# A change to a kernel

A Trainium2 kernel in raw Bass. Each change is traced through the code before it is run; then its result is given, and at the end why.

## The inputs

From the reference program:

~~~python
kernel_name = 'mk_gnn_preln_d2_gnn_r8_4a5d30'
~~~

The reference program's inputs, by name, type and shape:

~~~text
x: float32 [6250, 256]
src: int32 [106250]
dst: int32 [106250]
edge_attr_4: float32 [106250, 4]
edge_attr_8: float32 [106250, 8]
node_vec1: float32 [6250, 1]
L0_gnn_W_sc0: float32 [64, 64]
L0_gnn_W_sc1: float32 [64, 64]
L0_gnn_W_lin1_0: float32 [64, 64]
L0_gnn_W_lin1_1: float32 [64, 64]
L0_gnn_fc_w0: float32 [8, 64]
L0_gnn_fc_w1: float32 [64, 256]
L0_gnn_W_lin2_0: float32 [128, 64]
L0_gnn_W_lin2_1: float32 [128, 64]
L1_gnn_W0: float32 [256, 256]
L1_gnn_al0: float32 [4, 64]
L1_gnn_ar0: float32 [4, 64]
L1_gnn_b0: float32 [256]
L1_gnn_W1: float32 [256, 256]
L1_gnn_al1: float32 [4, 64]
L1_gnn_ar1: float32 [4, 64]
L1_gnn_b1: float32 [256]
~~~

## The kernel

This version passes the check below. Parts that the changes do not touch are left out, as marked.

~~~python
from contextlib import ExitStack
import concourse.bass as bass
from concourse import mybir
F32 = mybir.dt.float32
I32 = mybir.dt.int32
ACT = mybir.ActivationFunctionType
ALU = mybir.AluOpType
AX = mybir.AxisListType
P = 128
N = 6250
E = 106250
D = 256
MUL = 64
HEADS = 4
HF = D // HEADS
NBAS = 8
RN = 64
G = 8
# ... lines 19 to 22 left out
NW = 128
NB = 4
TW = NW // NB
PB = 2 * P
NPB = 2 * -(-(N + NW) // (2 * PB))
NC = NPB * PB
NT = NC // P
SPARE = NC - NW
QV = 3
VP = -(-(NG + NC // TW + 12) // QV)
VT = QV * VP
QT = VT // 4
REAL = NPB - 1
MIN_QUADS, MAX_QUADS = -(-NG // 4), -(-(NG + N // TW) // 4)
TR = G * HEADS
LANES = HEADS * (G + 1)
SCRATCH = 9476
ZW = D + 2 * HEADS
# ... lines 41 to 51 left out
def allocate(nc, ctx, io):
    m = Mem()
    m.io = io
# ... lines 55 to 57 left out
    def dram(name, shape, dt=F32):
        return nc.dram_tensor(name, shape, dt, kind="Internal").ap()
    m.h_rows = dram("h_rows", (NC, D))
    m.x_skip = dram("x_skip", (NC, D))
    m.x1_rows = dram("x1_rows", (NC, D))
    m.hT = [dram(f"hT{l}", (NPB, P, 2 * PB)) for l in range(2)]
    m.z_rows = [dram(f"z_rows{l}", (NC, ZW)) for l in range(2)]
# ... lines 65 to 69 left out
    m.nodes = sb("nodes", [P, 5 * NC])
# ... lines 71 to 83 left out
    m.cols = sb("cols", [P, TW])
    m.fc0 = sb("fc0_sb", [2 * NBAS, P])
    m.fc1 = sb("fc1_sb", [P, 4 * MUL])
    m.lin1 = sb("lin1_sb", [P, 2, 4 * MUL])
    m.lin2 = sb("lin2_sb", [P, 2, MUL])
    m.wz = [sb(f"wz{l}", [P, 2, ZW]) for l in range(2)]
    m.bias = [sb(f"bias{l}", [P, 2]) for l in range(2)]
    m.headsel = sb("headsel", [HEADS, 2, P])
    m.eps = sb("eps", [P, 1])
    m.lane_sel = sb("lane_sel", [LANES, P + HEADS])
    m.fac_mask = sb("fac_mask", [LANES, 3])
    m.perm = sb("perm", [LANES, 2 * LANES])
    m.lane_low = sb("lane_low", [LANES, 1])
    return m
def table_group(m, v):
    return m.tab[0:1, bass.ds(v, 1)]
def table_base(m, v):
    return m.tab[0:1, bass.ds(v + (VT + 1), 1)]
def load_group(eng, m, v):
    return eng.value_load(table_group(m, v), min_val=0, max_val=NG - 1)
def load_base(eng, m, v):
    return eng.value_load(table_base(m, v), min_val=0, max_val=SPARE)
def load_columns(eng, m, v):
    return eng.value_load(m.tab[0:1, bass.ds(v + (2 * VT + 1), 1)], min_val=0, max_val=NW)
def load_block(eng, m, quad):
    return eng.value_load(m.tab[0:1, bass.ds(quad + (3 * VT + 1), 1)], min_val=0, max_val=NPB - 1)
def load_rest(eng, m, last_quad):
    first = eng.value_load(m.tab[0:1, bass.ds(last_quad + (3 * VT + 1 + QT), 1)], min_val=0, max_val=REAL - 1)
    lead = eng.value_load(m.tab[0:1, bass.ds(last_quad + (3 * VT + 1 + 2 * QT), 1)], min_val=1, max_val=MAX_QUADS)
    return first, lead
def load_last_quad(eng, m):
# ... lines 115 to 122 stand in the diff
    return t[n * PB:(n + 1) * PB, :].rearrange("(p t) d -> p (t d)", t=2)
def rows_of(t, n):
    return t[bass.ds(n * PB, PB), :].rearrange("(t p) d -> p t d", p=P)
def tile(a, w=D):
    return a[:, 0:2 * w].rearrange("p (t d) -> p t d", t=2)
def chunks(a, c=2):
    return a.rearrange("p (c n) -> p c n", c=c)
def front_stage(nc, m):
    io = m.io
    V = nc.vector
    with ExitStack() as ctx:
        def sem(name):
            return m.sems.enter_context(nc.semaphore("fr_" + name))
        def ps(name):
            return ctx.enter_context(nc.psum_tensor("fr_" + name, [P, 512], F32))
        areas = [[m.nodes, 4 * NC, 5 * NC], [m.scratch, 0, SCRATCH]]
        def part(parts, width, dt=F32):
            area = next(a for a in areas if a[1] + width <= a[2])
            a = area[0][0:parts, area[1]:area[1] + width]
# ... lines 142 to 148 stand in the diff
        b.stat = [part(P, 12) for _ in range(2)]
        b.mv = [part(P, 4) for _ in range(4)]
        b.sd = [part(P, 2) for _ in range(4)]
        b.rs = [part(P, 2) for _ in range(4)]
        b.nm = [part(P, 1) for _ in range(4)]
        b.rz = [part(P, 4) for _ in range(4)]
        ends = part(1, 2 * NG, I32)
        first_i = part(1, NTILES, I32)
        last_i = part(1, NTILES, I32)
        first_f = part(1, NB * NG)
        spans = part(1, NB * NG)
        widest, wide, wins, ones_row, incl = [part(1, NG) for _ in range(5)]
        span, span7, span5 = [part(1, NG, I32) for _ in range(3)]
        rows3 = part(1, 3 * NG)
        total = part(1, 2, I32)
        ones_lhs = part(1, P)
        vcol = part(VP, QV)
        gcols = part(VP, NG)
        wide_area = part(P, 3 * QV * NG)
        hit, hit2 = wide_area[0:VP, 0:QV * NG], wide_area[0:VP, QV * NG:3 * QV * NG]
        wT = wide_area[:, 0:2 * D]
        step = part(VP, 7 * QV)
        step_i = part(VP, 3 * QV, I32)
        iota_i = part(P, 3, I32)
        quarter = part(P, 2)
        wide_cols = part(P, NW)
        line = part(NG, GE + 2, I32)
        flags = part(NG, (G + 1) * (P + 1))
        whole = part(NG, 2 * G)
        runs = part(NG, 2 * LANES)
        final_i = part(1, QT, I32)
        final = part(1, QT)
        quad_ones = part(1, QT)
        done_by = part(1, QT + 1)
        att_col = part(P, 8)
        head_of = part(P, 2 * HEADS)
        att_sel = part(P, 8 * HEADS)
        ps_rows, ps_first = ps("rows"), ps("first")
        pT = [ps(f"pT{u}") for u in range(2)]
        pO = [[ps(f"pO{u}{t}") for t in range(2)] for u in range(2)]
        x_in = [sem(f"x_in{r}") for r in range(X_SEMS)]
        st_skip = [sem(f"st_skip{r}") for r in range(X_SEMS)]
        st_blank = sem("st_blank")
        st_rows = [sem(f"st_rows{r}") for r in range(ROW_SLOTS)]
        (s_bn, s_mv, s_sd, s_rs, s_nm, s_rz, s_h, s_h_pool, s_pT, s_hT, s_pO, s_rows, s_skip) = [
            sem(n) for n in ("bn", "mv", "sd", "rs", "nm", "rz", "h", "h_pool", "pT", "hT", "pO", "rows", "skip")]
        (s_ends, s_edges, s_dstrows, s_lin1, s_nvec, s_w, s_zero, s_blank, s_ident, s_iota, s_lanes, s_heads, s_sel, s_dve, s_pairs,
         s_first, s_places, s_bc, s_tab, s_tabback, s_flags, s_attT, s_att_wT, s_att, s_att_out) = [
            sem(n) for n in ("ends", "edges", "dstrows", "lin1", "nvec", "weights", "zeroed", "blank", "ident", "iota", "lanes",
                             "heads", "sel", "dve", "pairs", "first", "places", "rows_broadcast", "table_stored", "table_loaded",
                             "flags_stored", "attT", "att_wT", "att", "att_out")]
        WEIGHTS = 2 + 2 + 3 + 6 + 6
        marks = {}
        block = ctx.enter_context(nc.Block())
# ... lines 203 to 212 stand in the diff
                rows_at = [io["dst_line"][k * GE:(NG + k) * GE].rearrange("(g j) -> g j", j=GE) for k in range(2)]
                sp.dma_start(line[:, 0:GE], rows_at[0]).then_inc(s_dstrows, 16)
                sp.dma_start(line[:, GE:GE + 2], rows_at[1][:, 0:2]).then_inc(s_dstrows, 16)
            def table_out():
                sp.wait_ge(s_dve, TABLE_DONE)
                for k in range(3):
                    sp.dma_start(m.steps_i[k, :].rearrange("(v q) -> v q", q=QV),
                                 step_i[:, k * QV:(k + 1) * QV]).then_inc(s_tab, 16)
                sp.dma_start(m.steps_f[0, :].rearrange("(v q) -> v q", q=QV),
                             step[:, 6 * QV:7 * QV]).then_inc(s_tab, 16)
            def table_in():
                sp.wait_ge(s_tab, 4 * 16)
                sp.dma_start(m.tab[:, 0:VT], m.steps_i[0:1, :]).then_inc(s_tabback, 16)
                sp.dma_start(m.tab[:, VT + 1:2 * VT + 1], m.steps_i[1:2, :]).then_inc(s_tabback, 16)
                sp.dma_start(m.tab[:, 2 * VT + 1:3 * VT + 1], m.steps_i[2:3, :]).then_inc(s_tabback, 16)
                sp.dma_start(m.minus_base[:, :], m.steps_f[0, :].partition_broadcast(P)).then_inc(s_tabback, 16)
            def flags_out():
                sp.wait_ge(s_dve, FLAGS_DONE)
                sp.dma_start(m.tile_flags.rearrange("g e j -> g (e j)"), flags).then_inc(s_flags, 16)
                sp.dma_start(m.run_flags, runs).then_inc(s_flags, 16)
            def attention_columns(l, name, k):
                for c in range(2):
                    here = slice(c * P, c * P + P)
                    at = 4 * l + 2 * k + c
                    weight(att_col[:, at:at + 1], io[f"{name}{l}"][here].rearrange("(p o) -> p o", o=1))
            def between(n):
                lo, hi = slice(0, MUL), slice(MUL, 2 * MUL)
                if n == 0:
                    line_rows()
                elif n == 1:
                    weight(m.fc0[0:NBAS, 0:RN], io["fc_w0"])
                    weight(m.fc0[NBAS:2 * NBAS, RN:2 * RN], io["fc_w0"])
                elif n == 2:
                    weight(m.fc1[0:RN, :], io["fc_w1"])
                    weight(m.fc1[RN:2 * RN, :], io["fc_w1"])
                elif n == 3:
                    weight(m.lin2[lo, 0, :], io["W_lin2_0"][hi, :])
                    weight(m.lin2[hi, 0, :], io["W_lin2_0"][lo, :])
                elif n == 4:
                    weight(m.lin2[:, 1, :], io["W_lin2_1"])
                    weight(m.bias[0][:, :], io["b0_t"])
                elif n in (5, 6):
                    l = n - 5
                    weight(m.wz[l][:, :, 0:D], io[f"W{l}"].rearrange("(c p) n -> p c n", p=P))
                elif n == 7:
                    table_out()
                elif n in (8, 9):
                    attention_columns(n - 8, "al", 0)
                elif n == 10:
                    table_in()
                elif n in (11, 12):
                    attention_columns(n - 11, "ar", 1)
                elif n == 13:
                    weight(m.bias[1][:, :], io["b1_t"])
                elif n == 14:
                    flags_out()
                elif n == 18:
                    sp.dma_start(m.src[:, :], io["src_t"]).then_inc(s_edges, 16)
                elif n == 19:
                    sp.dma_start(m.dst[:, :], io["dst_t"]).then_inc(s_edges, 16)
                elif n == 17:
                    sp.wait_ge(s_blank, 2)
                    for rows in (m.h_rows, m.x_skip):
                        sp.dma_start(pairs_of(rows, BLOCKS), m.nodes[:, 0:PAIRS]).then_inc(st_blank, 16)
                elif n == 20:
                    sp.dma_start(m.sh[:, :], io["sh_t"]).then_inc(s_edges, 16)
            def store(n):
                sp.wait_ge(s_rows, 2 * n + 2)
# ... lines 281 to 288 stand in the diff
            load(2)
            load(3)
# ... lines 291 to 300 stand in the diff
            sp.wait_ge(s_tabback, 64)
            sp.wait_ge(s_flags, 32)
            sp.wait_ge(s_edges, 48)
            sp.wait_ge(st_blank, 32)
            for r in range(ROW_SLOTS):
                sp.wait_ge(st_rows[r], 16 * len(range(r, BLOCKS, ROW_SLOTS)))
            for r in range(X_SEMS):
                sp.wait_ge(st_skip[r], 16 * len(range(r, BLOCKS, X_SEMS)))
        @block.gpsimd
        def _(pool):
            def counters():
                nc.gpsimd.iota(iota_i[:, 0:1], [[0, 1]], base=0, channel_multiplier=1)
                nc.gpsimd.iota(m.cols[:], [[1, TW]], base=0, channel_multiplier=0, allow_small_or_imprecise_dtypes=True)
                nc.gpsimd.iota(wide_cols, [[1, NW]], base=0, channel_multiplier=0, allow_small_or_imprecise_dtypes=True)
                nc.gpsimd.iota(gcols, [[1, NG]], base=0, channel_multiplier=0, allow_small_or_imprecise_dtypes=True)
                nc.gpsimd.iota(vcol, [[1, QV]], base=0, channel_multiplier=QV,
                               allow_small_or_imprecise_dtypes=True).then_inc(s_iota, 1)
                nc.gpsimd.memset(runs, LOW)
                nc.gpsimd.memset(flags, 0.0).then_inc(s_iota, 1)
            def lanes():
                nc.gpsimd.iota(m.drop[:], [[-1, TW]], base=0, channel_multiplier=1, allow_small_or_imprecise_dtypes=True)
                nc.gpsimd.memset(m.perm[:], 0.0)
                nc.gpsimd.memset(m.lane_sel[:], 0.0)
                nc.gpsimd.memset(m.fac_mask[:], 0.0)
                nc.gpsimd.memset(m.headsel[:], 0.0).then_inc(s_lanes, 1)
                pool.wait_ge(s_lanes, 1)
                sel = m.headsel[:, :, :].rearrange("h c (a f) -> h (c a) f", a=2)
                nc.gpsimd.affine_select(out=sel, in_=sel, compare_op=ALU.not_equal, fill=1.0, base=0,
                                        pattern=[[-1, HEADS], [0, HF]], channel_multiplier=1)
                fwd, bwd = [m.perm[:, k * LANES:(k + 1) * LANES].rearrange("r (h e) -> r h e", h=HEADS) for k in range(2)]
                for entries, lane, tiles in ((fwd[:, :, 1:G + 1], 0, G), (fwd[:, :, 0], G, 0),
# ... lines 332 to 337 left out
                half = m.fac_mask[:, 0:2]
                nc.gpsimd.affine_select(out=spread, in_=spread, compare_op=ALU.not_equal, fill=1.0, base=0,
                                        pattern=[[-EACH, 2], [0, HF]], channel_multiplier=1)
                nc.gpsimd.affine_select(out=half, in_=half, compare_op=ALU.is_ge, fill=LOW, base=0,
                                        pattern=[[-2 * EACH, 2]], channel_multiplier=1).then_inc(s_lanes, 1)
                pool.wait_ge(s_lanes, 2)
                nc.gpsimd.affine_select(out=spread, in_=spread, compare_op=ALU.not_equal, fill=1.0, base=-2 * EACH,
                                        pattern=[[-EACH, 2], [0, HF]], channel_multiplier=1)
                nc.gpsimd.affine_select(out=half, in_=half, compare_op=ALU.is_ge, fill=LOW, base=2 * EACH - 1,
                                        pattern=[[2 * EACH, 2]], channel_multiplier=-1)
                nc.gpsimd.affine_select(out=m.lane_sel[:, P:], in_=m.lane_sel[:, P:], compare_op=ALU.not_equal,
                                        fill=1.0, base=0, pattern=[[-EACH, HEADS]], channel_multiplier=1).then_inc(s_lanes, 1)
            def heads():
                nc.gpsimd.memset(head_of, 0.0).then_inc(s_heads, 1)
                pool.wait_ge(s_heads, 1)
                for half in range(2):
                    for c in range(2):
                        at = c * HEADS + 2 * c + half
                        ins = nc.gpsimd.memset(head_of[half * MUL:half * MUL + MUL, at:at + 1], 1.0)
                    ins.then_inc(s_heads, 1)
                    pool.wait_ge(s_heads, half + 2)
            def attention():
                pool.wait_ge(s_w, 16 * WEIGHTS)
                nc.gpsimd.tensor_tensor(
                    att_sel.rearrange("p (a c h) -> p a c h", a=4, c=2),
                    att_col.rearrange("p (a c o) -> p a c o", a=4, o=1).broadcast_to([P, 4, 2, HEADS]),
                    head_of.rearrange("p (o c h) -> p o c h", o=1, c=2).broadcast_to([P, 4, 2, HEADS]),
                    ALU.mult).then_inc(s_sel, 1)
            def zero(n):
                ins = nc.gpsimd.memset(m.nodes[:, n * 4 * PB:(n + 1) * 4 * PB], 0.0)
                if n == 0:
# ... lines 369 to 375 stand in the diff
                    pool.wait_ge(s_pT, n - 1)
                mean = b.mv[r][:, 2:3]
                nc.gpsimd.tensor_scalar(h[:, 0:MUL], x[:, 0:MUL], mean, 0.0, ALU.subtract, ALU.max)
                nc.gpsimd.tensor_scalar(h[:, MUL:D].rearrange("p (c v) -> p c v", c=3),
                                        x[:, MUL:D].rearrange("p (v c) -> p c v", c=3), mean, 0.0,
                                        ALU.subtract, ALU.max).then_inc(s_h_pool, 1)
            nc.gpsimd.memset(m.ident[:], 0.0).then_inc(s_blank, 1)
            pool.wait_ge(s_blank, 1)
            nc.gpsimd.affine_select(out=m.ident[:], in_=m.ident[:], compare_op=ALU.not_equal, fill=1.0, base=0,
                                    pattern=[[-1, P]], channel_multiplier=1).then_inc(s_ident, 1)
            counters()
            for n in range(BLOCKS):
                hidden(n)
                if n == 1:
                    lanes()
                elif n == 2:
# ... lines 392 to 399 stand in the diff
            def pair_scales():
                pe.wait_ge(s_ident, 1)
                pe.wait_ge(s_nvec, 16)
                for t in range(2):
                    for half in range(2):
                        ins = nc.tensor.matmul(ps_rows[half * MUL:half * MUL + MUL, t * NPB:(t + 1) * NPB],
                                               m.ident[:, t::2], m.nvec[:, half:NT:2], start=True, stop=True,
                                               skip_group_check=True)
                ins.then_inc(s_pairs, 1)
            def first_places():
                pe.wait_ge(s_dve, FIRST_DONE)
                nc.tensor.matmul(ps_first[:, 0:NB * NG], ones_lhs, first_f, start=True, stop=True).then_inc(s_first, 1)
            def table_rows():
                pe.wait_ge(s_dve, ROWS_DONE)
                nc.tensor.matmul(ps_rows[:, 0:3 * NG], ones_lhs, rows3, start=True, stop=True).then_inc(s_bc, 1)
            def att_transposes(l):
                if l == 0:
                    pe.wait_ge(s_w, 16 * WEIGHTS)
                    pe.wait_ge(s_dve, TABLE_DONE)
                    pe.wait_ge(s_places, 1)
                else:
                    pe.wait_ge(s_att_wT, 1)
                for c in range(2):
                    for o in range(2):
                        ins = nc.tensor.transpose(ps_first[:, c * D + o * P:c * D + (o + 1) * P],
                                                  m.wz[l][:, o, c * P:(c + 1) * P], m.ident[:])
                ins.then_inc(s_attT, 1)
            def att_terms(l):
                pe.wait_ge(s_att_wT, l + 1)
                pe.wait_ge(s_sel, 1)
                terms = att_sel.rearrange("p (l k c h) -> p l k c h", l=2, k=2, c=2)
                for o in range(2):
                    for c in range(2):
                        at = (2 * l + o) * 2 * HEADS
                        out = ps_rows[:, at:at + 2 * HEADS].rearrange("p (k h) -> p k h", k=2)
# ... lines 435 to 437 left out
            def transposes(n):
                h = tile(b.h[n % 2])
                for t in range(2):
                    pe.wait_ge(s_h if t == 0 else s_h_pool, n + 1)
                    for c in range(2):
                        ins = nc.tensor.transpose(pT[n % 2][:, c * PB + t * P:c * PB + (t + 1) * P],
                                                  h[:, t, c * P:(c + 1) * P], m.ident[:])
                ins.then_inc(s_pT, 1)
            def products(n):
                u = n % 2
                if n == 0:
                    pe.wait_ge(s_lin1, 8 * 16)
                pe.wait_ge(s_hT, n + 1)
                for t in range(2):
                    if n >= 2:
                        pe.wait_ge(s_rows, 2 * (n - 2) + t + 1)
                    for c in range(2):
                        out = pO[u][t][:, :].rearrange("p (k f) -> p k f", k=2)[:, :, c * P:(c + 1) * P]
                        ins = nc.tensor.matmul(out, b.hT[u][:, c * PB + t * P:c * PB + (t + 1) * P],
                                               m.lin1[:, c, :], start=(c == 0), stop=True, skip_group_check=True)
                    ins.then_inc(s_pO, 1)
            pair_scales()
            for n in range(1, BLOCKS + 2):
                if n - 1 < BLOCKS:
                    transposes(n - 1)
                if n >= 2:
                    products(n - 2)
                if n == 2:
                    first_places()
                elif n == 3:
                    table_rows()
                elif n in (18, 20):
                    att_transposes((n - 18) // 2)
                elif n in (19, 21):
                    att_terms((n - 19) // 2)
        @block.vector
        def _(dve):
            count = [0]
            def done(ins):
                count[0] += 1
                ins.then_inc(s_dve, 1)
# ... lines 479 to 486 stand in the diff
                dve.wait_ge(s_bn, n + 1)
                for t in range(2):
                    ins = V.bn_aggr(b.mv[r][:, 2 * t:2 * t + 2], b.stat[u][:, 6 * t:6 * t + 6])
                ins.then_inc(s_mv, 1)
            def scales(n):
                r = n % 4
                dve.wait_ge(s_sd, n + 1)
                V.reciprocal(b.rs[r], b.sd[r]).then_inc(s_rs, 1)
                dve.wait_ge(s_rs, n + 1)
                z = m.nvec[:, NT + 4 * n:NT + 4 * n + 4].rearrange("p (k t) -> p k t", k=2)
                V.tensor_tensor(b.rz[r].rearrange("p (k t) -> p k t", k=2), z,
                                b.rs[r].rearrange("p (o t) -> p o t", o=1).broadcast_to([P, 2, 2]), ALU.mult).then_inc(s_rz, 1)
# ... lines 499 to 505 stand in the diff
                    sk[:, t, MUL:D].rearrange("p (v c) -> p v c", c=3),
                    pO[n % 2][t][:, D + MUL:2 * D].rearrange("p (c v) -> p v c", c=3), zc,
                    sk[:, t, MUL:D].rearrange("p (v c) -> p v c", c=3), ALU.mult, ALU.add).then_inc(s_skip, 1)
            def pair_scales():
                dve.wait_ge(s_pairs, 1)
                z = m.nvec[:, NT:3 * NT].rearrange("p (n k t) -> p n k t", k=2, t=2)
                here = ps_rows[:, 0:2 * NPB].rearrange("p (t n) -> p n t", t=2)
                V.tensor_scalar(z[:, :, 0, :], here, INV_M, None, ALU.mult)
                done(V.tensor_scalar(z[:, :, 1, :], here, C_S * INV_M, None, ALU.mult))
            def step_counts():
                dve.wait_ge(s_ends, 48)
                done(V.tensor_copy(first_f, first_i[:, 0::2]))
                marks["first"] = count[0]
                done(V.tensor_tensor(spans, last_i[:, 1::2], first_i[:, 0::2], ALU.subtract))
                done(V.tensor_reduce(widest, spans.rearrange("o (g k) -> o g k", k=NB), AX.X, ALU.max))
                V.tensor_scalar(wide, widest, float(TW), None, ALU.is_ge)
                done(V.tensor_tensor(span, ends[:, NG:2 * NG], ends[:, 0:NG], ALU.subtract))
                V.tensor_scalar(span7, span, NW.bit_length() - 1, None, ALU.arith_shift_right)
                done(V.tensor_scalar(span5, span, TW.bit_length() - 1, None, ALU.arith_shift_right))
                done(V.tensor_tensor(wins, span5, span7, ALU.subtract))
                done(V.tensor_tensor(wins, wins, wide, ALU.mult))
                done(V.scalar_tensor_tensor(wins, wins, 1.0, span7, ALU.add, ALU.add))
                done(V.tensor_tensor_scan(incl, ones_row, wins, 0.0, ALU.mult, ALU.add))
                V.tensor_tensor(rows3[:, 0:NG], incl, wins, ALU.subtract)
                done(V.tensor_scalar(rows3[:, 2 * NG:3 * NG], wide, float(TW - NW), float(NW), ALU.mult, ALU.add))
                done(V.tensor_tensor(rows3[:, NG:2 * NG], rows3[:, 0:NG], rows3[:, 2 * NG:3 * NG], ALU.mult))
                done(V.tensor_tensor(rows3[:, NG:2 * NG], ends[:, 0:NG], rows3[:, NG:2 * NG], ALU.subtract))
                marks["rows"] = count[0]
                done(V.tensor_copy(total[:, 0:1], incl[:, NG - 1:NG]))
                done(V.tensor_scalar(total[:, 0:1], total[:, 0:1], 3.0, None, ALU.add))
                done(V.tensor_scalar(total[:, 1:2], total[:, 0:1], -4.0, None, ALU.add))
# ... lines 537 to 550 left out
            def table():
                dve.wait_ge(s_bc, 1)
                cnt, group, base, width, at, low, neg = [step[:, k * QV:(k + 1) * QV] for k in range(7)]
# ... lines 554 to 568 left out
                done(V.tensor_tensor(at, vcol, width, ALU.mult))
                done(V.tensor_tensor(at, at, base, ALU.add))
                done(V.tensor_scalar(low, at, float(SPARE), None, ALU.min))
# ... lines 572 to 576 left out
            def edge_flags():
                dve.wait_ge(s_dstrows, 32)
                dve.wait_ge(s_iota, 2)
                at = flags[:, 0:G * (P + 1)].rearrange("g (k j) -> g k j", k=G)
                V.tensor_tensor(at[:, :, 0:P], line[:, 0:GE].rearrange("g (k j) -> g k j", k=G),
                                line[:, 1:GE + 1].rearrange("g (k j) -> g k j", k=G), ALU.not_equal)
                V.tensor_tensor(at[:, :, P], line[:, P:GE + 1:P], line[:, P + 1:GE + 2:P], ALU.not_equal)
# ... lines 584 to 598 left out
            def block_places():
                dve.wait_ge(s_tabback, 64)
                block_of, first, lead = [m.tab[:, 3 * VT + 1 + k * QT:3 * VT + 1 + (k + 1) * QT] for k in range(3)]
                done(V.tensor_scalar(final_i, m.tab[:, VT + 1:2 * VT + 1:4], PB.bit_length() - 1, None, ALU.arith_shift_right))
# ... lines 603 to 610 left out
                done(V.scalar_tensor_tensor(final, done_by[:, 1:QT + 1], -float(NPB), final, ALU.add, ALU.mult))
# ... lines 612 to 618 left out
            for n in range(BLOCKS + 3):
                if n < BLOCKS:
# ... lines 621 to 623 left out
                if 1 <= n <= BLOCKS:
# ... lines 625 to 629 left out
                    step_counts()
                elif n == 3:
                    node_places()
                elif n == 4:
                    table()
                elif n == 5:
                    edge_flags()
                elif n == 8:
                    lane_places()
                elif n == 16:
                    block_places()
                elif n == 18:
                    second_weights()
            assert (marks["first"], marks["rows"], marks["table"], marks["flags"]) == (
                FIRST_DONE, ROWS_DONE, TABLE_DONE, FLAGS_DONE), marks
        @block.scalar
        def _(act):
            def first_layer():
                act.wait_ge(s_zero, 1)
                for c in range(2):
                    for half in range(2):
                        rows = slice(half * MUL, half * MUL + MUL)
                        at = half * MUL
                        scalar_part = c == 0 and half == 0
                        nc.scalar.dma_start(m.lin1[rows, c, at:at + MUL],
                                     io["W_lin1_0" if scalar_part else "W_lin1_1"]).then_inc(s_lin1, 16)
                        nc.scalar.dma_start(m.lin1[rows, c, 2 * MUL + at:2 * MUL + at + MUL],
                                     io["W_sc0" if scalar_part else "W_sc1"]).then_inc(s_lin1, 16)
            def deviation(n):
                r = n % 4
                act.wait_ge(s_mv, n + 1)
# ... lines 661 to 667 stand in the diff
                nc.scalar.activation(h[:, 0:MUL], x[:, 0:MUL], ACT.Relu, bias=b.nm[n % 4])
                nc.scalar.activation(h[:, MUL:D].rearrange("p (c v) -> p c v", c=3),
                                     x[:, MUL:D].rearrange("p (v c) -> p c v", c=3), ACT.Relu, bias=b.nm[n % 4]).then_inc(s_h, 1)
            def copy_hT(n):
                act.wait_ge(s_pT, n + 1)
                if n >= 2:
                    act.wait_ge(s_pO, 2 * (n - 1))
                nc.scalar.copy(b.hT[n % 2], pT[n % 2][:]).then_inc(s_hT, 1)
            def rows(n, t):
                r = n % ROW_SLOTS
                act.wait_ge(s_skip, 2 * n + t + 1)
                if t == 0 and n >= ROW_SLOTS:
                    act.wait_ge(st_rows[r], 16 * (n // ROW_SLOTS))
                zs = b.rz[n % 4][:, t:t + 1]
                nc.scalar.activation(tile(b.rows[r])[:, t, :], pO[n % 2][t][:, 0:D], ACT.Copy, scale=zs).then_inc(s_rows, 1)
            def edge_places():
                act.wait_ge(s_first, 1)
                nc.scalar.copy(m.first[:, :, 0:NB], ps_first[:, 0:NB * NG].rearrange("p (g j) -> p g j", j=NB))
                for j in range(NB):
                    at = slice(j * TW, (j + 1) * TW)
                    ins = nc.scalar.copy(m.first[at, :, NB], ps_first[at, j:NB * NG:NB])
                ins.then_inc(s_places, 1)
            def att_columns(l):
                act.wait_ge(s_attT, l + 1)
                if l == 1:
                    act.wait_ge(s_att, 1)
                nc.scalar.copy(wT, ps_first[:, :]).then_inc(s_att_wT, 1)
            def att_weights(l):
                act.wait_ge(s_att, l + 1)
                at = 2 * l * 2 * HEADS
                nc.scalar.copy(m.wz[l][:, :, D:ZW],
                               ps_rows[:, at:at + 4 * HEADS].rearrange("p (c j) -> p c j", c=2)).then_inc(s_att_out, 1)
            first_layer()
            for n in range(BLOCKS + 3):
                if n < BLOCKS:
                    deviation(n)
                    hidden(n)
                if 1 <= n <= BLOCKS:
# ... lines 706 to 742 left out
def one_hot(hot, k):
    at = ((k % 2) * NB + k // 2) * TW
    return hot[:, at:at + TW]
def conv_stage(nc, m):
    V = nc.vector
    UNIT = 4
    BLOCKS = 8
    with ExitStack() as ctx:
        def sem(name):
            return m.sems.enter_context(nc.semaphore("ce_" + name))
        free, free_nodes = [0], [4 * NC]
        def part(width, parts=P, slots=2):
            a = [m.scratch[0:parts, free[0] + u * width:free[0] + (u + 1) * width] for u in range(slots)]
            free[0] += slots * width
            assert free[0] <= SCRATCH
            return a
        def nodes_part(width, slots):
            a = [m.nodes[:, free_nodes[0] + u * width:free_nodes[0] + (u + 1) * width] for u in range(slots)]
            free_nodes[0] += slots * width
            assert free_nodes[0] <= 5 * NC
# ... lines 763 to 767 left out
        msg = nodes_part(UNIT * BLOCKS * MUL, 2)
        sums = nodes_part(BLOCKS * MUL, 1)[0]
# ... lines 770 to 777 left out
        node.y = nodes_part(4 * PB, 1)[0]
        node.h = node.y[:, 0:2 * D]
        node.x = nodes_part(2 * D, 1)[0]
        node.hT = part(2 * PB, slots=1)[0]
        node.rows = part(2 * ZW, slots=1)[0]
        node.zero = part(1, slots=1)[0]
# ... lines 784 to 786 left out
        ps_part = ctx.enter_context(nc.psum_tensor("ce_part", [P, BLOCKS * MUL], F32))
# ... lines 788 to 790 left out
        second.y = msg[0][:, 0:4 * PB]
        second.h = second.y[:, 0:2 * D]
        second.x, second.hT, second.rows = xg[0][:, 0:2 * D], xg[1][:, 0:2 * PB], xg[2][:, 0:2 * ZW]
        second.stat, second.mv, second.sd, second.rs, second.nm = [
            xg[3][:, at:at + w] for at, w in ((0, 12), (12, 4), (16, 2), (18, 2), (20, 2))]
# ... lines 796 to 800 left out
        x_in, y_in, s_pX, s_x1, s_bn, s_mv, s_sd, s_rs, s_nm, s_h, s_pT, s_hT, s_pZ, s_rows, st_x1, st_hT, st_rows, dve_go = [
            sem("node_" + n) for n in ("x_in", "y", "pX", "x1", "bn", "mv", "sd", "rs", "nm", "h", "pT", "hT", "pZ", "rows",
                                       "st_x1", "st_hT", "st_rows", "dve_go")]
        node_cols = chunks(m.nodes[:, 0:4 * NC], 4)
# ... lines 805 to 812 left out
        def _(sp):
            last_quad = load_last_quad(sp, m)
            def load(v):
                g = load_group(sp, m, v)
                sp.dma_start(ea8, m.io["ea8_t"][bass.ds(g * 2 * NBAS, 2 * NBAS), :]).then_inc(ea8_in, 16)
# ... lines 818 to 820 left out
            def load_x(n, k):
                sp.wait_ge(s_h, k + 1)
                sp.wait_ge(st_x1, k * 16 + 16)
                sp.dma_start(tile(node.x), rows_of(m.x_skip, n)).then_inc(x_in, 16)
            def load_second_x(n, k):
                sp.wait_ge(y_in, k)
                sp.dma_start(tile(second.x), rows_of(m.x_skip, n)).then_inc(x_in, 16)
# ... lines 828 to 873 left out
        def _(act):
# ... lines 875 to 945 left out
        def _(pool):
# ... lines 947 to 960 left out
        def _(pe):
# ... lines 962 to 976 left out
            def tile_sums(v, u, q):
# ... lines 978 to 981 left out
                for c in range(4):
                    for j in range(NB):
                        blocks = msg[q][:, j * BLOCKS * MUL:(j + 1) * BLOCKS * MUL].rearrange("p (b f) -> p b f", b=BLOCKS)
                        out = ps_part[j * TW:(j + 1) * TW, :].rearrange("p (b f) -> p b f", b=BLOCKS)
                        at = ((q * NB + j) * 4 + c) * TW
                        if c == 0:
                            here, these = out[:, 1:BLOCKS:2, :], blocks[:, 0:4, :]
                        else:
                            here, these = out[:, 0:2 * c + 1:2 * c, :], blocks[:, 3 + c:8:4 - c, :]
                        ins = nc.tensor.matmul(here, hots[u][:, at:at + TW], these,
# ... lines 992 to 1012 left out
            def transposes(k, b=node):
                h = tile(b.h)
                pe.wait_ge(s_h, k + 2)
                for c in range(2):
                    for t in range(2):
                        ins = nc.tensor.transpose(b.ps[:, c * PB + t * P:c * PB + (t + 1) * P],
                                                  h[:, t, c * P:(c + 1) * P], m.ident[:])
                ins.then_inc(s_pT, 1)
            def table(k, t):
# ... lines 1022 to 1024 left out
                for c in range(2):
                    ins = nc.tensor.matmul(ps_node[:, 0:ZW], node.hT[:, c * PB + t * P:c * PB + (t + 1) * P],
                                           m.wz[0][:, c, :], start=(c == 0), stop=(c == 1))
                ins.then_inc(s_pZ, 1)
            def last_table(k, t, b):
                pe.wait_ge(s_hT, k + 1)
                for c in range(2):
                    ins = nc.tensor.matmul(b.tables[t][:, 0:ZW], b.hT[:, c * PB + t * P:c * PB + (t + 1) * P],
# ... lines 1033 to 1073 left out
        def _(dve):
            last_quad = load_last_quad(dve, m)
            def products(v, r, q, gathered):
                u = (2 * r + q) % 4
                x = xg[u].rearrange("p (i b f) -> p i b f", i=UNIT, b=4)
                out = msg[q].rearrange("p (i b f) -> p i b f", i=UNIT, b=BLOCKS)
# ... lines 1080 to 1118 left out
            def add_window(v):
# ... lines 1120 to 1122 left out
                cols = m.nodes[:, 0:4 * NC].rearrange("p (c n) -> p c n", c=4)[:, :, bass.ds(base, NW)]
                V.tensor_tensor(cols, cols, ps_sum[:, :, :], ALU.add).then_inc(added, 1)
            def take_sums(n, k, windows, b=node):
# ... lines 1126 to 1128 left out
                at = node_cols[:, :, bass.ds(n * PB, PB)]
                V.tensor_copy(chunks(b.y, 4), at).then_inc(y_in, 1)
            def clear_sums(n, k):
                at = node_cols[:, :, bass.ds(n * PB, PB)]
                dve.wait_ge(y_in, k + 1).then_inc(dve_go, 1)
                V.tensor_copy(at[:, 0:3, :], node.zero.rearrange("p (c o) -> p c o", c=1).broadcast_to([P, 3, PB]))
            def state(n, k, loaded, b=node):
                x = tile(b.x)
                dve.wait_ge(x_in, loaded)
# ... lines 1138 to 1183 left out
            V.memset(node.zero, 0.0)
# ... lines 1185 to 1203 left out
def gat_stage(nc, m, layer):
    V = nc.vector
    with ExitStack() as ctx:
        def sem(name):
            return m.sems.enter_context(nc.semaphore(f"ge{layer}_" + name))
        def sb(name, shape, dt=F32):
            return ctx.enter_context(nc.sbuf_tensor(f"ge{layer}_" + name, shape, dt))
        def ps(name, shape):
            return ctx.enter_context(nc.psum_tensor(f"ge{layer}_" + name, shape, F32))
        free, free_scratch = [3 * NC], [0]
        def part(width, parts=P):
            a = m.nodes[0:parts, free[0]:free[0] + width]
            free[0] += width
            assert free[0] <= 5 * NC
            return a
# ... lines 1219 to 1241 left out
        node.x, node.h, node.hT, node.skip = [part(2 * PB) for _ in range(4)]
        node.rows = part(2 * ZW)
        node.den = part(PB, HEADS)
        node.zero = part(1)
# ... lines 1246 to 1252 left out
        ps_part = ps("part", [P, 512])
        ps_sum = [ps(f"sum{u}", [P, 512]) for u in range(2)]
        second = Mem()
        second.x, second.h, second.hT, second.skip = [zg[0][:, i * 2 * PB:(i + 1) * 2 * PB] for i in range(4)]
        second.rows = zg[1][:, 0:2 * ZW]
        second.den = zg[1][0:HEADS, 2 * ZW:2 * ZW + PB]
# ... lines 1259 to 1268 left out
        (x_in, skip_in, s_max, s_den, s_pR, s_t, s_v, s_neg, s_ex, s_em, s_hT, s_pT, s_pZ, s_rows, st_hT, st_rows) = [
            sem("node_" + n) for n in ("x_in", "skip_in", "max", "den", "pR", "t", "v", "neg", "ex", "em", "hT", "pT", "pZ",
# ... lines 1271 to 1289 left out
        def head_rows(r, k, h):
            at = k * ZW + h * HF
            return zg[r][:, at:at + HF]
        @block.sync
        def _(sp):
# ... lines 1295 to 1305 left out
            def load_x(n, k):
                sp.wait_ge(s_hT, k + 1)
                sp.dma_start(node.x, m.hT[layer][bass.ds(n, 1), :, :].rearrange("o p n -> (o p) n")).then_inc(x_in, 16)
# ... lines 1309 to 1311 left out
            def load_second(n, k):
                sp.wait_ge(s_den, k)
                sp.dma_start(second.x, m.hT[layer][bass.ds(n, 1), :, :].rearrange("o p n -> (o p) n")).then_inc(x_in, 16)
# ... lines 1315 to 1319 left out
            def store_rows(n, k, b=node):
# ... lines 1321 to 1323 left out
                else:
                    sp.dma_start(rows_of(m.io["out"], n), tile(b.rows)).then_inc(st_rows, 16)
# ... lines 1326 to 1375 left out
        def _(act):
# ... lines 1377 to 1407 left out
            def step(quad, r, ahead):
# ... lines 1409 to 1415 left out
                for k in range(1, G, 2):
                    for h in range(HEADS):
                        at = k * ZW + D + h
                        ins = nc.scalar.activation(head_rows(r, k, h), head_rows(r, k, h), ACT.Copy,
                                                   scale=zg[r][:, at:at + 1])
# ... lines 1421 to 1442 left out
        def _(pool):
# ... lines 1444 to 1456 left out
        def _(pe):
# ... lines 1458 to 1478 left out
            def line_up(v):
                pe.wait_ge(ends_ready, v + 1).then_inc(pe_go, 1)
                for k in range(2):
                    at = slice(k * LANES, (k + 1) * LANES)
                    ins = nc.tensor.matmul(lv[:, at], ends[:, P - 1 + k:P + k], m.perm[:, at],
# ... lines 1484 to 1521 left out
            def spread(k, b=node):
# ... lines 1523 to 1525 left out
                for c in range(2):
                    ins = nc.tensor.matmul(b.ps[:, c * PB:(c + 1) * PB], m.headsel[:, c, :], b.den,
                                           start=(c == 0), stop=True, skip_group_check=True)
                ins.then_inc(s_pR, 1)
            def table(k, t):
# ... lines 1531 to 1533 left out
                for c in range(2):
                    ins = nc.tensor.matmul(ps_node[:, 0:ZW], node.hT[:, c * PB + t * P:c * PB + (t + 1) * P],
                                           m.wz[1][:, c, :], start=(c == 0), stop=(c == 1))
                ins.then_inc(s_pZ, 1)
            def last_table(k, t, b):
                pe.wait_ge(s_hT, k + 2)
                for c in range(2):
                    ins = nc.tensor.matmul(b.tables[t][:, 0:ZW], b.hT[:, c * PB + t * P:c * PB + (t + 1) * P],
                                           m.wz[1][:, c, :], start=(c == 0), stop=(c == 1))
                ins.then_inc(s_pZ, 1)
            def to_rows(k, b=node):
                pe.wait_ge(s_hT, k + 2)
                for t in range(2):
                    for c in range(2):
                        ins = nc.tensor.transpose(b.ps[:, t * D + c * P:t * D + (c + 1) * P],
                                                  b.hT[:, c * PB + t * P:c * PB + (t + 1) * P], m.ident[:])
# ... lines 1550 to 1608 left out
        def _(dve):
            last_quad = load_last_quad(dve, m)
            cols = m.nodes[:, 0:2 * NC].rearrange("p (c n) -> p c n", c=2)
            den = m.nodes[0:HEADS, 2 * NC:3 * NC]
# ... lines 1613 to 1677 left out
            def denominators(n, k, windows, b=node):
# ... lines 1679 to 1681 left out
                V.tensor_scalar(b.den, den[:, bass.ds(n * PB, PB)], 1e-30, None, ALU.max).then_inc(s_max, 1)
                dve.wait_ge(s_max, k + 1)
                V.reciprocal(b.den, b.den).then_inc(s_den, 1)
            def node_state(n, k, loaded, b=node):
                x, t = chunks(b.x), chunks(b.ps[:, :])
                dve.wait_ge(x_in, loaded)
                dve.wait_ge(s_pR, k + 2)
                V.tensor_tensor(t, cols[:, :, bass.ds(n * PB, PB)], t, ALU.mult).then_inc(s_t, 1)
# ... lines 1690 to 1694 left out
            def clear_sums(n):
                every = chunks(m.nodes[:, 0:3 * NC], 3)
                V.tensor_copy(every[:, :, bass.ds(n * PB, PB)],
                              node.zero.rearrange("p (c o) -> p c o", c=1).broadcast_to([P, 3, PB]))
# ... lines 1699 to 1709 left out
            V.memset(node.zero, 0.0)
# ... lines 1711 to 1787 left out
def build(nc, io):
    with ExitStack() as ctx:
        m = allocate(nc, ctx, io)
# ... lines 1791 to 1798 left out
def kernel(**inputs):
# ... lines 1800 to 1811 left out
    arrays = {
        "x": padded(a["x"], NC),
        "nvec_t": np.ascontiguousarray(padded(a["node_vec1"], NC).reshape(NT, P).T),
# ... lines 1815 to 1829 left out
    io = {k: nc.dram_tensor(k, v.shape, mybir.dt.from_np(v.dtype), kind="ExternalInput").ap() for k, v in arrays.items()}
    io["out"] = nc.dram_tensor("out", (NC, D), F32, kind="ExternalOutput").ap()
    build(nc, io)
    r = run(nc, [arrays], core_ids=[0])
    return r.results[0]["out"][:N]
~~~

## The check

Each version is built for the chip and then run in the instruction-level simulator with its race detector on. The run must end, and the outputs must be finite and agree with the reference within bounds. A version can fail by a data race, a semaphore race, a deadlock, NaN or inf, wrong values, a read of memory that it has not written, or a refusal by the build. The simulator fills memory that was never written with NaN and refuses most reads of bytes that still belong to an earlier tile. The race detector takes semaphore waits and drains, with what follows from them, as order. Queue order serves between TensorE's matmuls and transposes, except in the row-tile case below; on another engine it does not order a compute instruction's write after an earlier compute instruction's read, whatever the distance. It also counts as data races, when nothing orders them, two engines on one PSUM bank and 32-partition quadrant, reads included; two matmuls from different row tiles of one tiling mode into one bank and quadrant; and two Pool instructions in which different Q7 cores both read or both write the same 16 partitions, the cores being counted from each operand's start partition. A wait on an engine's compute instruction covers its earlier compute instructions. Most reads of SBUF or PSUM bytes last written under another tensor's name are refused, padding included.

## Change 1, to the kernel above

~~~diff
--- before.py
+++ after.py
@@ -115,8 +115,11 @@
     return eng.value_load(m.nsteps[0:1, 1:2], min_val=MIN_QUADS - 1, max_val=MAX_QUADS - 1)
 PAIRS = 2 * D
 X_SLOTS = 8
-X_SEMS = X_SLOTS
-AHEAD = 6
+MORE = 10
+FREE = 3 * NC // (4 * PB)
+X_SEMS = 13
+AHEAD = 10
+FIRST_LOADS = AHEAD
 BLOCKS = NPB - 1
 ROW_SLOTS = 3
 def pairs_of(t, n):
@@ -142,7 +145,9 @@
             area[1] += width
             return a if dt == F32 else a.bitcast(dt)
         b = Mem()
-        b.x = [part(P, PAIRS) for _ in range(X_SLOTS)]
+        early = [part(P, PAIRS) for _ in range(X_SLOTS)]
+        more = [m.nodes[:, at:at + PAIRS] for at in range(3 * NC, 3 * NC + MORE * PAIRS, PAIRS)]
+        b.x = early + more + [early[n % X_SLOTS] for n in range(BLOCKS - X_SLOTS - MORE)]
         b.h = [part(P, PAIRS) for _ in range(2)]
         b.hT = [part(P, 2 * PB) for _ in range(2)]
         b.rows = [part(P, PAIRS) for _ in range(ROW_SLOTS)]
@@ -203,10 +208,10 @@
         @block.sync
         def _(sp):
             def load(n):
-                r = n % X_SLOTS
-                if n >= X_SLOTS:
-                    sp.wait_ge(st_skip[r], 16 * (n // X_SLOTS))
-                sp.dma_start(b.x[r], pairs_of(io["x"], n)).then_inc(x_in[r], 16)
+                before = n - X_SLOTS - MORE
+                if before >= 0:
+                    sp.wait_ge(st_skip[before % X_SEMS], 16 * (before // X_SEMS + 1))
+                sp.dma_start(b.x[n], pairs_of(io["x"], n)).then_inc(x_in[n % X_SEMS], 16)
             def weight(dst, src):
                 sp.dma_start(dst, src).then_inc(s_w, 16)
             def line_rows():
@@ -281,8 +286,7 @@
                 r = n % ROW_SLOTS
                 sp.dma_start(pairs_of(m.h_rows, n), b.rows[r]).then_inc(st_rows[r], 16)
                 sp.wait_ge(s_skip, 2 * n + 2)
-                r = n % X_SLOTS
-                sp.dma_start(pairs_of(m.x_skip, n), b.x[r]).then_inc(st_skip[r], 16)
+                sp.dma_start(pairs_of(m.x_skip, n), b.x[n]).then_inc(st_skip[n % X_SEMS], 16)
             load(0)
             load(1)
             sp.dma_start(m.nvec[:, 0:NT], io["nvec_t"]).then_inc(s_nvec, 16)
@@ -291,10 +295,10 @@
             sp.dma_start(ends, io["dst_ends"]).then_inc(s_ends, 16)
             sp.dma_start(first_i, io["dst_t"][0:1, :]).then_inc(s_ends, 16)
             sp.dma_start(last_i, io["dst_t"][P - 1:P, :]).then_inc(s_ends, 16)
-            for n in range(4, X_SLOTS):
+            for n in range(4, FIRST_LOADS):
                 load(n)
             for n in range(BLOCKS):
-                if X_SLOTS <= n + AHEAD < BLOCKS:
+                if FIRST_LOADS <= n + AHEAD < BLOCKS:
                     load(n + AHEAD)
                 between(n)
                 store(n)
@@ -369,7 +373,7 @@
                     ins.then_inc(s_blank, 1)
             def hidden(n):
                 u, r = n % 2, n % 4
-                x, h = tile(b.x[n % X_SLOTS])[:, 1, :], tile(b.h[u])[:, 1, :]
+                x, h = tile(b.x[n])[:, 1, :], tile(b.h[u])[:, 1, :]
                 pool.wait_ge(s_mv, n + 1)
                 nc.gpsimd.tensor_scalar(b.nm[r], b.mv[r][:, 0:1], -1.0, None, ALU.mult).then_inc(s_nm, 1)
                 if n >= 2:
@@ -392,8 +396,11 @@
                     heads()
                 elif n == 17:
                     attention()
-                zero(n)
-            for n in range(BLOCKS, NPB):
+                if n < FREE:
+                    zero(n)
+            for n in range(X_SLOTS, X_SLOTS + MORE):
+                pool.wait_ge(st_skip[n % X_SEMS], 16 * (n // X_SEMS + 1))
+            for n in range(FREE, NPB):
                 zero(n)
         @block.tensor
         def _(pe):
@@ -479,8 +486,8 @@
                 dve.wait_ge(s_dve, count[0])
             def statistics(n):
                 u, r = n % 2, n % 4
-                dve.wait_ge(x_in[n % X_SLOTS], 16 * (n // X_SLOTS + 1))
-                x = tile(b.x[n % X_SLOTS])
+                dve.wait_ge(x_in[n % X_SEMS], 16 * (n // X_SEMS + 1))
+                x = tile(b.x[n])
                 for t in range(2):
                     ins = V.bn_stats(b.stat[u][:, 6 * t:6 * t + 6], x[:, t, :])
                 ins.then_inc(s_bn, 1)
@@ -499,7 +506,7 @@
             def skip(n, t):
                 dve.wait_ge(s_pO, 2 * n + t + 1)
                 dve.wait_ge(s_rz, n + 1)
-                sk = tile(b.x[n % X_SLOTS])
+                sk = tile(b.x[n])
                 zc = b.rz[n % 4][:, 2 + t:3 + t]
                 V.scalar_tensor_tensor(sk[:, t, 0:MUL], pO[n % 2][t][:, D:D + MUL], zc, sk[:, t, 0:MUL], ALU.mult, ALU.add)
                 V.scalar_tensor_tensor(
@@ -661,7 +668,7 @@
                 var = b.mv[r].rearrange("p (t k) -> p t k", k=2)[:, :, 1]
                 nc.scalar.activation(b.sd[r], var, ACT.Sqrt, bias=m.eps[:, 0:1]).then_inc(s_sd, 1)
             def hidden(n):
-                x, h = tile(b.x[n % X_SLOTS])[:, 0, :], tile(b.h[n % 2])[:, 0, :]
+                x, h = tile(b.x[n])[:, 0, :], tile(b.h[n % 2])[:, 0, :]
                 act.wait_ge(s_nm, n + 1)
                 if n >= 2:
                     act.wait_ge(s_pT, n - 1)
~~~

### Trace

1. The hunks in order.
- Constants: `X_SEMS = 13`, `AHEAD = 10`, `FIRST_LOADS = 10`, `MORE = 10`, and `FREE`. The semaphore lists `x_in` and `st_skip` grow from 8 to 13 each.
- `b.x` becomes a list per block: eight early slots, ten slots in `m.nodes` from `3 * NC`, then early slots again.
- `load(n)`: new slot index, new `st_skip` wait, `x_in[n % X_SEMS]`.
- `store(n)`: reads `b.x[n]`, increments `st_skip[n % X_SEMS]`.
- Issue loop: ten loads first, then `load(n + 10)`.
- Pool `hidden` reads `b.x[n]`.
- Pool `zero(n)`: inside the loop only for `n < FREE`; the rest after new waits on `st_skip`.
- Vector `statistics` and `skip`, Scalar `hidden`: new slot and semaphore indices.

2. Numbers. `N + NW` is 6378, and 6378 / 512 rounds up to 13, so `NPB` = 26, `NC` = 6656, `BLOCKS` = 25. `3 * NC` = 19968, `4 * NC` = 26624, and `FREE` = 19968 // 1024 = 19. `PAIRS` = 512, so the ten new slots are columns 19968 to 25088. The front's own `part` areas in `m.nodes` begin at 26624. No overlap, and no SBUF is added.

3. The list `b.x`. It has 8 + 10 + 7 = 25 entries. Blocks 0 to 7 have `early[0..7]`, blocks 8 to 17 have the new slots, and blocks 18 to 24 have `early[0..6]`. In `load(n)`, `before = n - 18` names the block that last held the slot: 18 follows 0, and 24 follows 6. The indices agree.

4. Is a slot reloaded too early? `load(18)` is issued at loop 8 and waits for `st_skip[0]` at 16. `load(24)`, at loop 14, waits for `st_skip[6]` at 16. Store 13 is the next to increment `st_skip[0]` and comes later on the same queue than that wait; store 19 likewise follows the wait for `st_skip[6]`. Only the intended store can meet these seven waits, and the stores they wait for are already issued, so no cycle arises here.

5. Can `x_in` be met by two loads? Loads n and n + 13 share a semaphore. `load(n + 13)` is issued at loop n + 3, after `store(n + 2)` has waited for `s_skip` at 2n + 6. That follows the skip of block n + 2, hence `statistics(n)` and its `x_in` wait. Trips: load 13 at loop 3, load 24 at loop 14, both behind the statistics of blocks 0 and 11. The reuse is ordered.

6. The early zeroing. `zero(18)` ends at column 19 * 1024 = 19456, below 19968. The zeroes inside the loop thus never touch a new slot. `zero(19)` covers 19456 to 20480 and does reach the first one; `zero(25)` ends at 26624. All of the area is still zeroed. `between(17)` reads `m.nodes[:, 0:PAIRS]` after `s_blank` reaches 2, and those columns belong to `zero(0)`, still at n = 0.

7. The late zeroing must follow the stores of blocks 8 to 17. The wait is `pool.wait_ge(st_skip[n % X_SEMS], 16 * (n // X_SEMS + 1))`.
- Blocks 8 to 12: `st_skip[8..12]` at 16.
- Blocks 13 to 17: `st_skip[0..4]` at 32.
On `st_skip[0]` the increments are stores 0 and 13, 32 in total, so 32 needs both. The same holds for 14 to 17. On `st_skip[12]` only store 12 exists. These six waits are sound.

8. `st_skip[8]` remains: it receives store 8 and also store 21, since 21 % 13 = 8. The wait is for 16 of a final 32. Can store 21's increments meet it? Pool reaches the wait after `hidden(24)`, which needs `s_mv` at 25 and `s_pT` at 23. Neither holds back store 21 until Pool has passed. Store 21 needs `s_rows` at 44 and `s_skip` at 44, which belong to block 21 and are progressing at the same time.

9. Is store 8 complete before store 21 is issued, through some other wait? The sync queue waits on `st_skip` only in `load(18..24)`, that is indices 0 to 6, and in the totals at the end. None of those loads names index 8, and the totals come after every store. `act.wait_ge(st_rows[r], 16 * (n // ROW_SLOTS))` does cover the `h_rows` store of block 8, but that is a different DMA from the `x_skip` store. A later `h_rows` store's completion does not stand for an earlier `x_skip` store either: the Trainium skill's page on DMA bandwidth and descriptors says that completion is not FIFO per issuing engine, and that two DMAs in flight sharing one semaphore can fill each other's count. Nothing printed orders store 8's completion before store 21.

10. The same pairing holds for 9 with 22, 10 with 23 and 11 with 24. Four Pool waits at 16 can therefore be met by increments of two unordered DMAs. Behind them, `zero(19)` and later would overwrite slots that a store may still be reading, a data race that follows from the same cause. Store 7 with 20 on `st_skip[7]` has only the final total of 32 as a wait, so it is harmless.

11. Remaining accesses. Vector `skip` writes `b.x[n]` in place after `pO`, which follows both hidden halves through the transposes. Pool's late waits depend on stores, and stores depend on no late zero, so there is no deadlock. The final `st_skip` totals use `range(r, BLOCKS, X_SEMS)`: 2 for r up to 11, 1 for r = 12, matching the increments. Ten more semaphores against the 256 on the core, of which some are reserved, cannot be totalled from the printed lines.

12. Weighing. Slots, reloads and loads close. The fault is the four waits of step 10: in time store 8 will usually have finished long before, so values would come out right, but the order is not established by any wait. The forecast is that the detector reports a semaphore race on `st_skip[8]`. The doubt is whether it takes same-queue DMAs as ordered through the later `st_rows` waits, in which case the version would pass.

Verdict before the run: it fails with a semaphore race (chance of passing: 27 in 100).

### Result

The version passed the check. It also gave the right result on a Trainium2 chip.

## Why change 1 passed

A near version deadlocked:

~~~text
DeadlockException: Deadlock detected!
simulate(): machine quiescent with 32 timeline(s) still parked — deadlock:
  core 0 I-102: parked on SemWait { wait: SyncWait { sync_type: semaphore, id: 141, ant_name: Some("fr_rows"), wait_mode: sem_ge_imm, wait_value: Some(12), wait_reg: None }, receive_overhead_ns: 0 }
  core 0 I-1035: parked on SemWait { wait: SyncWait { sync_type: semaphore, id: 108, ant_name: Some("fr_x_in8"), wait_mode: sem_ge_imm, wait_value: Some(16), wait_reg: None }, receive_overhead_ns: 7 }
[cut]
~~~

From that version to this one:

~~~diff
--- before.py
+++ after.py
@@ -120,4 +120,5 @@
 X_SEMS = 13
 AHEAD = 10
+FIRST_LOADS = AHEAD
 BLOCKS = NPB - 1
 ROW_SLOTS = 3
@@ -295,8 +296,8 @@
             sp.dma_start(first_i, io["dst_t"][0:1, :]).then_inc(s_ends, 16)
             sp.dma_start(last_i, io["dst_t"][P - 1:P, :]).then_inc(s_ends, 16)
-            for n in range(4, X_SLOTS):
+            for n in range(4, FIRST_LOADS):
                 load(n)
             for n in range(BLOCKS):
-                if X_SLOTS <= n + AHEAD < BLOCKS:
+                if FIRST_LOADS <= n + AHEAD < BLOCKS:
                     load(n + AHEAD)
                 between(n)
~~~

Two things could have broken.

First, every block needs a load. With `for n in range(4, FIRST_LOADS):` loads 0 to 9 go out first. The loop's `load(n + AHEAD)` then issues 10 to 24. The near version stopped its first loads at `X_SLOTS`, 8, while its loop began at 10, so blocks 8 and 9 were never loaded. Its message fits: `fr_x_in8` at 16 is `statistics(8)`, and `fr_rows` at 12 is `store(5)`, which likely starves behind the stalled Vector queue. Load 21 shares `x_in[8]` but comes at trip 11, after that store.

Second, Pool waits for 16 on `st_skip[8]` to `st_skip[11]`, which stores 21 to 24 also increment. `act.wait_ge(st_rows[r], 16 * (n // ROW_SLOTS))` separates them. Before `rows(12, 0)` it needs 64 on `st_rows[0]`, so the `h_rows` store of block 9, issued after `x_skip` store 8, has finished.

By `pairs_of`, these stores have 128 partitions outermost. The Trainium skill's DMA page then gives k = 16, and says each engine's increment lands only after that engine's earlier writes. Store 8's increments have therefore landed before store 21 is issued. The same line covers the other three pairs: before `rows(13, 0)`, `rows(14, 0)` and `rows(15, 0)` it awaits the `h_rows` stores of blocks 10, 11 and 12, each issued after `x_skip` stores 9, 10 and 11 in turn. That the detector counts this order is likely, as the pass suggests.

The trace in hindsight. Step 9 went wrong: "Nothing printed orders store 8's completion before store 21." It took "completion is not FIFO per issuing engine" as covering every pair of DMAs. The page's example is a later k = 1 DMA after an earlier k = 16 one. Step 9 never worked out k for these stores. The printed `rearrange("(p t) d -> p (t d)", t=2)` gives 128 partitions, so both stores use all 16 engines. It named only block 8's own `h_rows` store, which is issued before the `x_skip` store, and dismissed any later one by the same reading, though block 9's is issued after it and is awaited.

Step 10 falls with it: neither the four waits nor `zero(19)` onwards are left unordered. The warning about two DMAs in flight sharing a semaphore does not apply, since store 8 has finished before store 21 starts. Step 8 is right that Pool does not hold store 21 back, but Scalar's wait does. Step 12 repeats the error in "the order is not established by any wait"; the doubt it names, the later `st_rows` waits, was the right lead.

No step checked that loads 0 to 24 are all issued, the point on which the near version failed.

To carry over. When a prefetch distance changes, check that the first loads and the loop together cover every block. When two DMAs share a semaphore, work out k for them and for any later awaited DMA on that queue before calling them unordered.
